# Second result pair moved to GpSimd, and the FFN stage rescheduled over the last trips of the pipelined Flamingo block

A Trainium2 kernel in raw Bass, reviewed for correctness before it was run.

## The reference

~~~python
import numpy as np
import jax
import jax.numpy as jnp
def _softmax(x, axis=-1):
    return jax.nn.softmax(x, axis=axis)
def _gelu(x):
    return jax.nn.gelu(x, approximate=True)
def _silu(x):
    return jax.nn.silu(x)
def _sigmoid(x):
    return jax.nn.sigmoid(x)
def _layernorm(x, axis=-1, eps=1e-05):
    m = jnp.mean(x, axis=axis, keepdims=True)
    v = jnp.var(x, axis=axis, keepdims=True)
    return (x - m) / jnp.sqrt(v + eps)
def _scatter_add(tgt, idx, src, axis=0):
    return tgt.at[idx].add(src)
def _segment_sum(src, seg, n):
    return jax.ops.segment_sum(src, seg, n)
kernel_name = 'mk_flamingo_gated_d1_seqx_r4_bf30a1'
def setup_inputs(seed: int=0):
    np.random.seed(seed)
    _w = jnp.asarray
    def _rec_inputs():
        import jax
        import jax.numpy as jnp
        _rk = jax.random.key(seed)
        x = -0.0003929 + 0.9999 * jax.random.normal(jax.random.fold_in(_rk, 1), (16, 128, 256), jnp.float32)
        _lenS = 128 - jax.random.randint(jax.random.fold_in(_rk, 7), (16,), 0, max(1, 128 // 4) + 1, jnp.int32)
        _lenS2 = 128 - jax.random.randint(jax.random.fold_in(_rk, 8), (16,), 0, max(1, 128 // 4) + 1, jnp.int32)
        _ctx_1024P = jax.random.normal(jax.random.fold_in(_rk, 11), (16, 16, 256), jnp.float32)
        _ctx_1024c = jax.random.dirichlet(jax.random.fold_in(_rk, 511), 0.3 * jnp.ones((16,), jnp.float32), (16, 128))
        _ctx_1024t = jnp.einsum('bsk,bkd->bsd', _ctx_1024c, _ctx_1024P)
        _ctx_1024t = _ctx_1024t * jax.lax.rsqrt(jnp.mean(jnp.square(_ctx_1024t)) + 1e-12) * 0.953939
        ctx_1024 = 2.81802e-05 + 1.00001 * (_ctx_1024t + 0.3 * jax.random.normal(jax.random.fold_in(_rk, 611), (16, 128, 256), jnp.float32))
        _g = jax.random.normal(jax.random.fold_in(_rk, 9001), (2, 1), jnp.float32)
        _g = jnp.sign(_g) * jnp.maximum(jnp.abs(_g), 1.0) + (_g == 0) * 1.0
        g_xattn = _g[0]
        g_ffn = _g[1]
        return (x, ctx_1024, g_xattn, g_ffn)
    x, ctx_1024, g_xattn, g_ffn = _rec_inputs()
    def _L0_xattn_setup():
        import jax, jax.numpy as jnp
        import numpy as np
        WINDOW_SIZE = 20
        NEG_BIG = -100000000.0
        def band_mask(S):
            idx = jnp.arange(S)
            return jnp.where(jnp.abs(idx[:, None] - idx[None, :]) <= WINDOW_SIZE, 0.0, NEG_BIG).astype(jnp.float32)
        key = jax.random.key(seed)
        k1, k2, k3, k4 = jax.random.split(key, 4)
        B, S, Dq, Dk = (8, 512, 256, 256)
        queries = jax.random.normal(k1, (B, S, Dq), dtype=jnp.float32)
        keys = jax.random.normal(k2, (B, S, Dk), dtype=jnp.float32)
        lim = 1.0 / np.sqrt(Dk)
        W_reduce = jax.random.uniform(k3, (Dq, Dk), jnp.float32, -lim, lim)
        b_reduce = jax.random.uniform(k4, (Dq,), jnp.float32, -lim, lim)
        return {'queries': queries, 'keys': keys, 'W_reduce': W_reduce, 'b_reduce': b_reduce}
    _L0_xattn_all = _L0_xattn_setup()
    _L0_xattn_in = {k: v for k, v in _L0_xattn_all.items() if k in ('W_reduce', 'b_reduce')}
    del _L0_xattn_all
    def _L0_ffn_setup():
        import jax, jax.numpy as jnp
        import numpy as np
        FEATURES = 256
        D_IN = 256
        def fp8_gemm_optimized(x, input_scale, kernel, kernel_scale):
            s_in = input_scale[0]
            s_k = kernel_scale[0]
            x_q = (x.astype(jnp.float32) / s_in).astype(jnp.float8_e4m3fn)
            k_q = (kernel.astype(jnp.float32) / s_k).astype(jnp.float8_e4m3fn)
            y = jnp.dot(x_q.astype(jnp.float32), k_q.astype(jnp.float32), preferred_element_type=jnp.float32)
            return y * (s_in * s_k)
        key = jax.random.key(seed)
        kx, kk, kb = jax.random.split(key, 3)
        x = jax.random.normal(kx, (4, 2048, D_IN), dtype=jnp.float32)
        limit = np.sqrt(6.0 / (D_IN + FEATURES)).astype(np.float32)
        kernel = jax.random.uniform(kk, (D_IN, FEATURES), dtype=jnp.float32, minval=-limit, maxval=limit).astype(jnp.bfloat16)
        input_scale = jnp.ones((1,), dtype=jnp.float32)
        kernel_scale = jnp.ones((1,), dtype=jnp.float32)
        bias = jnp.zeros((FEATURES,), dtype=jnp.bfloat16)
        return {'x': x, 'kernel': kernel, 'input_scale': input_scale, 'kernel_scale': kernel_scale, 'bias': bias}
    _L0_ffn_all = _L0_ffn_setup()
    _L0_ffn_in = {k: v for k, v in _L0_ffn_all.items() if k in ('kernel', 'input_scale', 'kernel_scale', 'bias')}
    del _L0_ffn_all
    return {'x': x, 'ctx_1024': ctx_1024, 'g_xattn': g_xattn, 'g_ffn': g_ffn, 'L0_xattn_W_reduce': _L0_xattn_in['W_reduce'], 'L0_xattn_b_reduce': _L0_xattn_in['b_reduce'], 'L0_ffn_kernel': _L0_ffn_in['kernel'], 'L0_ffn_input_scale': _L0_ffn_in['input_scale'], 'L0_ffn_kernel_scale': _L0_ffn_in['kernel_scale'], 'L0_ffn_bias': _L0_ffn_in['bias']}
def reference(x, ctx_1024, g_xattn, g_ffn, L0_xattn_W_reduce, L0_xattn_b_reduce, L0_ffn_kernel, L0_ffn_input_scale, L0_ffn_kernel_scale, L0_ffn_bias):
    import jax
    import jax.numpy as jnp
    def _L0_xattn_ref(queries, keys, W_reduce, b_reduce):
        import jax, jax.numpy as jnp
        import numpy as np
        WINDOW_SIZE = 20
        NEG_BIG = -100000000.0
        def band_mask(S):
            idx = jnp.arange(S)
            return jnp.where(jnp.abs(idx[:, None] - idx[None, :]) <= WINDOW_SIZE, 0.0, NEG_BIG).astype(jnp.float32)
        values = keys
        keys_r = jnp.einsum('bkd,qd->bkq', keys, W_reduce) + b_reduce
        sims = jnp.einsum('bqd,bkd->bqk', queries, keys_r)
        sims = sims + band_mask(queries.shape[1])
        weights = jax.nn.softmax(sims, axis=-1)
        return jnp.einsum('bqk,bkd->bqd', weights, values)
    def _L0_ffn_ref(x, kernel, input_scale, kernel_scale, bias):
        import jax, jax.numpy as jnp
        import numpy as np
        FEATURES = 256
        D_IN = 256
        def fp8_gemm_optimized(x, input_scale, kernel, kernel_scale):
            s_in = input_scale[0]
            s_k = kernel_scale[0]
            x_q = (x.astype(jnp.float32) / s_in).astype(jnp.float8_e4m3fn)
            k_q = (kernel.astype(jnp.float32) / s_k).astype(jnp.float8_e4m3fn)
            y = jnp.dot(x_q.astype(jnp.float32), k_q.astype(jnp.float32), preferred_element_type=jnp.float32)
            return y * (s_in * s_k)
        dtype = jnp.bfloat16
        x = x.astype(dtype)
        orig_shape = x.shape
        x2 = x.reshape(-1, x.shape[-1])
        y = fp8_gemm_optimized(x2, input_scale, kernel, kernel_scale)
        y = y.astype(dtype) + bias
        return y.reshape(orig_shape[:-1] + (FEATURES,))
    x = x + jnp.tanh(g_xattn[0]) * _L0_xattn_ref(_layernorm(x, axis=-1), ctx_1024, L0_xattn_W_reduce, L0_xattn_b_reduce)
    x = x + jnp.tanh(g_ffn[0]) * _L0_ffn_ref(_layernorm(x, axis=-1), L0_ffn_kernel, L0_ffn_input_scale, L0_ffn_kernel_scale, L0_ffn_bias)
    return x
_drawn_inputs = setup_inputs
def setup_inputs(seed=0):
    import zlib
    import numpy as np
    out = dict(_drawn_inputs(seed))
    spreads = {'L0_ffn_bias': (0.0, 0.1)}
    factors = {}
    for name, (base, spread) in spreads.items():
        noise = np.random.default_rng([zlib.crc32(name.encode()), seed]).standard_normal(out[name].shape)
        drawn = base * np.exp(spread * noise) if base else spread * noise
        out[name] = jnp.asarray(drawn.astype(out[name].dtype))
    for name, factor in factors.items():
        out[name] = (out[name] * factor).astype(out[name].dtype)
    return out
~~~

## The kernel before

This version passed the check below.

~~~python
from contextlib import ExitStack
import concourse.bass as bass
from concourse import mybir
F32 = mybir.dt.float32
BF16 = mybir.dt.bfloat16
FP8 = mybir.dt.float8e4
I32 = mybir.dt.int32
ALU = mybir.AluOpType
ACT = mybir.ActivationFunctionType
P = 128
WINDOW = 20
EPS = 1e-5
OUTSIDE = 1e30
ROUND_4_BITS = 1.5 * 2.0 ** 20
E4M3_LEAST_NORMAL = 2.0 ** -6
E4M3_LARGEST_FINITE = 3.4e38 / 464
CHIP_E4M3_LARGEST = 240.0
WARM_UP = 8
def flamingo_block(nc, x, x_t, ctx, ctx_t, w_t, small, ffn_consts, out):
    D = 256
    DC = D // P
    PAIR = 2 * D
    PAIRS = x.shape[1] // PAIR
    NB = 2
    LAST = PAIRS - 1
    ASIDE = LAST - 2
    assert x.shape[0] == P and PAIRS >= 8 and PAIRS % 2 == 0
    with ExitStack() as stack:
        def sb(name, shape, dt=F32):
            return stack.enter_context(nc.sbuf_tensor(name, shape, dt))
        def bank(name, shape, dt=F32):
            return stack.enter_context(nc.psum_tensor(name, shape, dt))
        def sem(name):
            return stack.enter_context(nc.semaphore(name))
        x_sb = sb("x_sb", [P, PAIRS * PAIR])
        ctx_sb = sb("ctx_sb", [P, PAIRS * PAIR])
        ctxt_sb = sb("ctxt_sb", [P, PAIRS * PAIR])
        xt_sb = sb("xt_sb", [P, 2, DC, NB, P])
        keys_sb = sb("keys_sb", [P, 2, DC, NB, P])
        neg_sb = sb("neg_sb", [P, 2, NB, P])
        probs_sb = sb("probs_sb", [P, 2, NB, P])
        probst_sb = sb("probst_sb", [P, 2, NB, P])
        normed_sb = sb("normed_sb", [P, 2, NB, DC, P], BF16)
        quant_sb = sb("quant_sb", [P, 2, NB, DC, P], FP8)
        scaled_sb = sb("scaled_sb", [P, NB, DC * P])
        wide_sb = sb("wide_sb", [P, 2, NB, DC, P], BF16)
        y_sb = sb("y_sb", [P, 2, NB, D], BF16)
        gated_sb = sb("gated_sb", [P, NB * D])
        negmin_sb = sb("negmin_sb", [P, 2, NB])
        rowsum_sb = sb("rowsum_sb", [P, 2, NB])
        recip_sb = sb("recip_sb", [P, 2, NB])
        bn1_sb = sb("bn1_sb", [P, 2, NB, 6])
        mv1_sb = sb("mv1_sb", [P, 2, NB, 2])
        var1_sb = sb("var1_sb", [P, 2, NB])
        rstd1_sb = sb("rstd1_sb", [P, 2, NB])
        bn2_sb = sb("bn2_sb", [P, 2, NB, 6])
        mv2_sb = sb("mv2_sb", [P, 2, NB, 2])
        var2_sb = sb("var2_sb", [P, 2, NB])
        negmean2_sb = sb("negmean2_sb", [P, 2, NB])
        rstd2_sb = sb("rstd2_sb", [P, 2, NB])
        w_sb = sb("w_sb", [P, DC, D])
        wc_sb = sb("wc_sb", [P, DC, D])
        wstat_sb = sb("wstat_sb", [P, DC + 1, 6])
        wmean_sb = sb("wmean_sb", [P, DC + 1, 2])
        small_sb = sb("small_sb", [P, 4 + DC + D])
        scal_sb = small_sb[:, 0:4]
        bcol_sb = small_sb[:, 4:4 + DC]
        brow_sb = small_sb[:, 4 + DC:4 + DC + D]
        bc_sb = sb("bc_sb", [P, DC])
        ffnc_sb = sb("ffnc_sb", [P, (DC + NB) * D], BF16)
        wf_sb = ffnc_sb[:, 0:DC * D]
        bias_sb = ffnc_sb[:, DC * D:(DC + NB) * D].rearrange("p (b f) -> p b f", b=NB)
        wq_sb = sb("wq_sb", [P, DC, D], BF16)
        tanh_sb = sb("tanh_sb", [P, 2])
        inv_sb = sb("inv_sb", [P, 2])
        prod_sb = sb("prod_sb", [P, 1])
        half_sb = sb("half_sb", [P, NB])
        band_sb = sb("band_sb", [P, P])
        ident_sb = sb("ident_sb", [P, P])
        identb_sb = sb("identb_sb", [P, P], BF16)
        is_wide_sb = sb("is_wide_sb", [P, 1], I32)
        wscaled_sb = sb("wscaled_sb", [P, DC * D])
        magic_sb = sb("magic_sb", [P, DC * D])
        rounded_sb = sb("rounded_sb", [P, DC * D], BF16)
        spoil_sb = sb("spoil_sb", [P, DC * D], BF16)
        warm_sb = sb("warm_sb", [P, PAIR], BF16)
        keys_ps = bank("keys_ps", [P, DC, NB * P])
        scores_ps = [bank(f"scores_ps{h}", [P, 512]) for h in range(NB)]
        probst_ps = bank("probst_ps", [P, 4, P])
        attn_ps = [bank(f"attn_ps{h}", [P, 512]) for h in range(NB)]
        normedt_ps = bank("normedt_ps", [P, 2 * NB, DC, P], BF16)
        ffn_ps = bank("ffn_ps", [P, NB, D])
        def normedt_at(p, h):
            if p == LAST and h == 1:
                return scores_ps[1][:, 0:P].bitcast(BF16).rearrange("p (c r) -> p c r", c=DC)
            return normedt_ps[:, h]
        def keys_at(p, o):
            return ffn_ps[:, 0] if p == 0 and o == 1 else keys_ps[:, o, :]
        def ffn_at(p, h):
            return (attn_ps[0], scores_ps[0])[h][:, 0:D] if p == LAST else ffn_ps[:, h, :]
        x_landed = [sem("x_landed0"), sem("x_landed1")]
        xt_landed = [sem("xt_landed0"), sem("xt_landed1")]
        ctx_landed = [sem("ctx_landed0"), sem("ctx_landed1")]
        ctxt_landed = [sem("ctxt_landed0"), sem("ctxt_landed1")]
        w_landed = [sem("w_landed0"), sem("w_landed1")]
        small_landed = sem("small_landed")
        ffn_landed = sem("ffn_landed")
        stored = sem("stored")
        pool_step = sem("pool_step")
        consts_made = sem("consts_made")
        tanh_made = sem("tanh_made")
        scales_made = sem("scales_made")
        wstats_done = sem("wstats_done")
        wmeans_done = sem("wmeans_done")
        w_centred = sem("w_centred")
        b_centred = sem("b_centred")
        zeros_made = sem("zeros_made")
        wide_decided = sem("wide_decided")
        magic_made = sem("magic_made")
        weights_rounded = sem("weights_rounded")
        dve_step = sem("dve_step")
        wq_made = sem("wq_made")
        keys_done = sem("keys_done")
        first_keys_copied = sem("first_keys_copied")
        keys_copied = sem("keys_copied")
        scores_done = sem("scores_done")
        masked = sem("masked")
        probs_done = sem("probs_done")
        probst_done = sem("probst_done")
        probst_copied = sem("probst_copied")
        attn_done = sem("attn_done")
        recip_done = sem("recip_done")
        resid_done = sem("resid_done")
        bn1_done = sem("bn1_done")
        stats1_done = sem("stats1_done")
        var1_done = sem("var1_done")
        rstd1_done = sem("rstd1_done")
        bn2_done = sem("bn2_done")
        stats2_done = sem("stats2_done")
        var2_done = sem("var2_done")
        rstd2_done = sem("rstd2_done")
        var2_last = sem("var2_last")
        normed = sem("normed")
        normedt_done = sem("normedt_done")
        quantized = sem("quantized")
        scaled_done = sem("scaled_done")
        ffn_done = sem("ffn_done")
        y_copied = sem("y_copied")
        y_biased = sem("y_biased")
        result_done = sem("result_done")
        aside_done = sem("aside_done")
        block = stack.enter_context(nc.Block())
        def landed_count(p, parity):
            return (p - parity) * 8 + 16
        def take_magic(link, u, magic):
            link(nc.vector.tensor_scalar(magic.bitcast(I32), u.bitcast(I32), 0x7F800000, None, ALU.bitwise_and))
            return nc.vector.tensor_scalar(magic, magic, E4M3_LEAST_NORMAL, ROUND_4_BITS, ALU.max, ALU.mult)
        def spoil_overflows(link, rounded, zeros_or_nan, out_e4m3):
            link(nc.vector.tensor_scalar(zeros_or_nan, rounded, E4M3_LARGEST_FINITE, 0.0, ALU.mult, ALU.mult))
            return nc.vector.tensor_tensor(out_e4m3, rounded, zeros_or_nan, ALU.add)
        def branch(engine, program):
            engine.wait_ge(wide_decided, 1)
            is_wide = engine.value_load(is_wide_sb[0:1, 0:1], min_val=0, max_val=1)
            with engine.If(is_wide == 0):
                program(False)
            with engine.Else():
                program(True)
        def cols(p, start, size):
            return bass.ds(p * PAIR + start, size)
        @block.sync
        def _(sp):
            def load(p, parity, first=False):
                for dst, src, landed in ((ctxt_sb, ctx_t, ctxt_landed), (x_sb, x, x_landed), (ctx_sb, ctx, ctx_landed)):
                    if not first:
                        sp.wait_ge(landed[parity], landed_count(p - 2, parity))
                    sp.dma_start(dst[:, cols(p, 0, PAIR)], src[:, cols(p, 0, PAIR)]).then_inc(landed[parity], 16)
                    if dst is x_sb and first and p == 0:
                        sp.dma_start(ffnc_sb[:, :], ffn_consts).then_inc(ffn_landed, 16)
                    if dst is ctxt_sb:
                        if first and p == 0:
                            sp.dma_start(small_sb[:, :], small).then_inc(small_landed, 16)
                        if not first:
                            sp.wait_ge(scores_done, (p - 2) * NB + NB)
                        sp.dma_start(xt_sb[:, parity].rearrange("p c b r -> p (c b r)"),
                                     x_t[:, cols(p, 0, PAIR)]).then_inc(xt_landed[parity], 16)
            def store(p):
                if p == ASIDE:
                    sp.wait_ge(aside_done, 2)
                else:
                    sp.wait_ge(result_done, p * NB + (NB if p < ASIDE else 0))
                sp.dma_start(out[:, cols(p, 0, PAIR)], x_sb[:, cols(p, 0, PAIR)]).then_inc(stored, 16)
            def store_last(h):
                sp.wait_ge(result_done, (LAST - 1) * NB + h + 1)
                sp.dma_start(out[:, cols(LAST, h * D, D)], x_sb[:, cols(LAST, h * D, D)]).then_inc(stored, 16)
            def step(i, parity):
                if i + 2 < PAIRS:
                    load(i + 2, parity)
                if i >= 3:
                    store(i - 3)
            for c in range(DC):
                sp.dma_start(w_sb[:, c, :], w_t[:, c * D:(c + 1) * D]).then_inc(w_landed[c], 16)
            load(0, 0, first=True)
            load(1, 1, first=True)
            for i in range(PAIRS):
                step(i, i % 2)
            store(LAST - 1)
            store(ASIDE)
            for h in range(NB):
                store_last(h)
            sp.wait_ge(stored, 16 * (LAST + NB))
        @block.gpsimd
        def _(pool):
            made = [0]
            def link(ins):
                made[0] += 1
                ins.then_inc(pool_step, 1)
                pool.wait_ge(pool_step, made[0])
            link(nc.gpsimd.memset(ident_sb[:, :], 0.0))
            link(nc.gpsimd.affine_select(out=ident_sb[:, :], in_=ident_sb[:, :], compare_op=ALU.not_equal, fill=1.0,
                                         base=0, pattern=[[-1, P]], channel_multiplier=1))
            link(nc.gpsimd.memset(half_sb[:, :], -0.5))
            link(nc.gpsimd.memset(band_sb[:, :], 0.0))
            link(nc.gpsimd.affine_select(out=band_sb[:, :], in_=band_sb[:, :], compare_op=ALU.is_ge, fill=OUTSIDE,
                                         base=WINDOW, pattern=[[-1, P]], channel_multiplier=1))
            link(nc.gpsimd.affine_select(out=band_sb[:, :], in_=band_sb[:, :], compare_op=ALU.is_ge, fill=OUTSIDE,
                                         base=WINDOW, pattern=[[1, P]], channel_multiplier=-1))
            nc.gpsimd.tensor_copy(identb_sb[:, :], ident_sb[:, :]).then_inc(consts_made, 1)
            def rstd1(p, s):
                pool.wait_ge(stats1_done, p * NB + NB)
                nc.gpsimd.tensor_scalar(var1_sb[:, s, :], mv1_sb[:, s, :, 1], 1.0, EPS,
                                        ALU.mult, ALU.add).then_inc(var1_done, 1)
                pool.wait_ge(var1_done, p + 1)
                nc.gpsimd.tensor_tensor(rstd1_sb[:, s, :], var1_sb[:, s, :], half_sb[:, :],
                                        ALU.pow).then_inc(rstd1_done, 1)
            def norm2(p, s):
                pool.wait_ge(stats2_done, p * NB + NB)
                nc.gpsimd.tensor_scalar(var2_sb[:, s, :], mv2_sb[:, s, :, 1], 1.0, EPS,
                                        ALU.mult, ALU.add).then_inc(var2_done, 1)
                nc.gpsimd.tensor_scalar(negmean2_sb[:, s, :], mv2_sb[:, s, :, 0], -1.0, 0.0,
                                        ALU.mult, ALU.add).then_inc(var2_done, 1)
                pool.wait_ge(var2_done, p * 2 + 2)
                nc.gpsimd.tensor_tensor(rstd2_sb[:, s, :], var2_sb[:, s, :], half_sb[:, :],
                                        ALU.pow).then_inc(rstd2_done, 1)
                pool.wait_ge(rstd2_done, p + 1)
                for h in range(NB):
                    nc.gpsimd.tensor_scalar(normed_sb[:, s, h].rearrange("p c r -> p (c r)"), x_sb[:, cols(p, h * D, D)],
                                            negmean2_sb[:, s, h:h + 1], rstd2_sb[:, s, h:h + 1],
                                            ALU.add, ALU.mult).then_inc(normed, 1)
            def step(i, parity):
                if i + 1 < PAIRS:
                    rstd1(i + 1, 1 - parity)
                if i >= 1:
                    norm2(i - 1, 1 - parity)
            pool.wait_ge(small_landed, 16)
            nc.gpsimd.tensor_scalar(is_wide_sb[:, :], scal_sb[:, 2:3], scal_sb[:, 2:3], D / CHIP_E4M3_LARGEST ** 2,
                                    ALU.mult, ALU.is_lt).then_inc(wide_decided, 1)
            def round_weights():
                pool.wait_ge(magic_made, 1)
                nc.gpsimd.tensor_tensor(wscaled_sb[:, :], wscaled_sb[:, :], magic_sb[:, :],
                                        ALU.add).then_inc(weights_rounded, 1)
                pool.wait_ge(weights_rounded, 1)
                nc.gpsimd.tensor_tensor(rounded_sb[:, :], wscaled_sb[:, :], magic_sb[:, :],
                                        ALU.subtract).then_inc(weights_rounded, 1)
            rstd1(0, 0)
            round_weights()
            for i in range(PAIRS):
                step(i, i % 2)
            for h in range(NB):
                pool.wait_ge(var2_last, h + 1)
                nc.gpsimd.tensor_tensor(rstd2_sb[:, LAST % 2, h:h + 1], var2_sb[:, LAST % 2, h:h + 1], half_sb[:, 0:1],
                                        ALU.pow).then_inc(rstd2_done, 1)
            pool.wait_ge(y_biased, ASIDE + 1)
            nc.gpsimd.tensor_scalar(gated_sb[:, :], y_sb[:, ASIDE % 2].rearrange("p b f -> p (b f)"),
                                    tanh_sb[:, 1:2], 0.0, ALU.mult, ALU.add).then_inc(aside_done, 1)
            pool.wait_ge(aside_done, 1)
            xs = x_sb[:, cols(ASIDE, 0, PAIR)]
            nc.gpsimd.tensor_tensor(xs, xs, gated_sb[:, :], ALU.add).then_inc(aside_done, 1)
        @block.scalar
        def _(act):
            nc.scalar.preload_act_table(ACT.Exp)
            act.wait_ge(small_landed, 16)
            nc.scalar.activation(tanh_sb[:, :], scal_sb[:, 0:2], ACT.Tanh).then_inc(tanh_made, 1)
            def copy_keys(p, s):
                for c in range(DC):
                    act.wait_ge(keys_done, p + DC if p != 0 else c + 1)
                    ins = nc.scalar.activation(keys_sb[:, s, c].rearrange("p b k -> p (b k)"), keys_at(p, c),
                                               ACT.Identity, bias=bc_sb[:, c:c + 1])
                    if p == 0:
                        ins.then_inc(first_keys_copied, 1)
                if p > 0:
                    ins.then_inc(keys_copied, 1)
            def softmax(p, s):
                for h in range(NB):
                    act.wait_ge(masked, p * NB + h + 1)
                    nc.scalar.activation(probs_sb[:, s, h], neg_sb[:, s, h], ACT.Exp, bias=negmin_sb[:, s, h:h + 1],
                                         scale=-1.0, accum_out=rowsum_sb[:, s, h:h + 1]).then_inc(probs_done, 1)
            def copy_probst(p, s):
                act.wait_ge(probst_done, p + 1)
                if p == 0:
                    act.wait_ge(tanh_made, 1)
                nc.scalar.activation(probst_sb[:, s], probst_ps[:, 0:NB, :], ACT.Copy,
                                     scale=tanh_sb[:, 0:1]).then_inc(probst_copied, 1)
            def scale_wide(p, h):
                nc.scalar.activation(scaled_sb[:, h], normedt_at(p, h).rearrange("p c r -> p (c r)"), ACT.Copy,
                                     scale=inv_sb[:, 0:1]).then_inc(scaled_done, 1)
            def quantize(p, s, wide):
                act.wait_ge(normedt_done, p + 1)
                if p == 0:
                    act.wait_ge(scales_made, 2)
                if wide:
                    for h in range(NB):
                        scale_wide(p, h)
                    return
                nc.scalar.activation(quant_sb[:, s].rearrange("p b c r -> p (b c r)"),
                                     normedt_ps[:, 0:NB].rearrange("p b c r -> p (b c r)"), ACT.Copy,
                                     scale=inv_sb[:, 0:1], saturate=False).then_inc(quantized, 1)
            def copy_y(p, s):
                act.wait_ge(ffn_done, p + 1)
                if p >= 2:
                    act.wait_ge(result_done, (p - 1) * NB)
                nc.scalar.activation(y_sb[:, s], ffn_ps[:, :, :], ACT.Copy, scale=prod_sb[:, 0:1]).then_inc(y_copied, 1)
            def quantize_last(h, wide):
                act.wait_ge(normedt_done, LAST + h + 1)
                if wide:
                    scale_wide(LAST, h)
                    return
                nc.scalar.activation(quant_sb[:, LAST % 2, h], normedt_at(LAST, h), ACT.Copy,
                                     scale=inv_sb[:, 0:1], saturate=False).then_inc(quantized, 1)
            def copy_y_last(h):
                act.wait_ge(ffn_done, LAST + h + 1)
                act.wait_ge(aside_done, 1)
                nc.scalar.activation(y_sb[:, LAST % 2, h], ffn_at(LAST, h), ACT.Copy,
                                     scale=prod_sb[:, 0:1]).then_inc(y_copied, 1)
            def program(wide):
                def step(i, parity):
                    softmax(i, parity)
                    if i >= 2:
                        quantize(i - 2, parity, wide)
                    copy_probst(i, parity)
                    if i < LAST:
                        copy_keys(i + 1, 1 - parity)
                    if i >= 2:
                        copy_y(i - 2, parity)
                act.wait_ge(b_centred, 1)
                copy_keys(0, 0)
                for i in range(PAIRS):
                    step(i, i % 2)
                quantize(LAST - 1, 1 - LAST % 2, wide)
                copy_y(LAST - 1, 1 - LAST % 2)
                quantize_last(0, wide)
                quantize_last(1, wide)
                for h in range(NB):
                    copy_y_last(h)
            branch(act, program)
        @block.vector
        def _(dve):
            made = [0]
            def link(ins):
                made[0] += 1
                ins.then_inc(dve_step, 1)
                dve.wait_ge(dve_step, made[0])
            def centre_weights():
                for c in range(DC):
                    dve.wait_ge(w_landed[c], 16)
                    nc.vector.bn_stats(wstat_sb[:, c, :], w_sb[:, c, :]).then_inc(wstats_done, 1)
                for c in range(DC):
                    dve.wait_ge(wstats_done, c + 1)
                    nc.vector.bn_aggr(wmean_sb[:, c, :], wstat_sb[:, c, :]).then_inc(wmeans_done, 1)
                for o in range(DC):
                    for c in range(DC):
                        dve.wait_ge(wmeans_done, c + 1)
                        nc.vector.tensor_scalar(wc_sb[:, c, o * P:(o + 1) * P], w_sb[:, c, o * P:(o + 1) * P],
                                                wmean_sb[:, c, 0:1], -1.0,
                                                ALU.subtract, ALU.mult).then_inc(w_centred, 1)
            def centre_bias():
                dve.wait_ge(small_landed, 16)
                link(nc.vector.bn_stats(wstat_sb[:, DC, :], brow_sb))
                link(nc.vector.bn_aggr(wmean_sb[:, DC, :], wstat_sb[:, DC, :]))
                nc.vector.tensor_scalar(bc_sb[:, :], bcol_sb, wmean_sb[:, DC, 0:1], -1.0,
                                        ALU.subtract, ALU.mult).then_inc(b_centred, 1)
            def scales():
                nc.vector.tensor_scalar(prod_sb[:, :], scal_sb[:, 2:3], scal_sb[:, 3:4], None,
                                        ALU.mult).then_inc(scales_made, 1)
                nc.vector.reciprocal(inv_sb[:, :], scal_sb[:, 2:4]).then_inc(scales_made, 1)
            def scale_weights():
                dve.wait_ge(ffn_landed, 16)
                dve.wait_ge(scales_made, 2)
                link(nc.vector.tensor_scalar(wscaled_sb[:, :], wf_sb, inv_sb[:, 1:2], None, ALU.mult))
                take_magic(link, wscaled_sb[:, :], magic_sb[:, :]).then_inc(magic_made, 1)
            def finish_weights():
                dve.wait_ge(weights_rounded, 2)
                spoil_overflows(link, rounded_sb[:, :], spoil_sb[:, :],
                                wq_sb[:, :, :].rearrange("p c f -> p (c f)")).then_inc(wq_made, 1)
            def bn1(p, s, h):
                if h == 0:
                    dve.wait_ge(x_landed[s], landed_count(p, s))
                nc.vector.bn_stats(bn1_sb[:, s, h, :], x_sb[:, cols(p, h * D, D)]).then_inc(bn1_done, 1)
            def aggr1(p, s):
                dve.wait_ge(bn1_done, p * NB + NB)
                for h in range(NB):
                    nc.vector.bn_aggr(mv1_sb[:, s, h, :], bn1_sb[:, s, h, :]).then_inc(stats1_done, 1)
            def mask(p, s):
                dve.wait_ge(rstd1_done, p + 1)
                for h in range(NB):
                    dve.wait_ge(scores_done, p * NB + h + 1)
                    nc.vector.tensor_tensor_reduce(neg_sb[:, s, h], scores_ps[h][:, 0:P], band_sb[:, :],
                                                   rstd1_sb[:, s, h:h + 1], 3e38, ALU.add, ALU.min,
                                                   negmin_sb[:, s, h:h + 1]).then_inc(masked, 1)
            def residual(p, s):
                dve.wait_ge(recip_done, p + 1)
                for h in range(NB):
                    dve.wait_ge(attn_done, p * NB + h + 1)
                    xs = x_sb[:, cols(p, h * D, D)]
                    nc.vector.scalar_tensor_tensor(out=xs, in0=attn_ps[h][:, 0:D], scalar=recip_sb[:, s, h:h + 1], in1=xs,
                                                   op0=ALU.mult, op1=ALU.add).then_inc(resid_done, 1)
            def bn2(p, s, h):
                dve.wait_ge(resid_done, p * NB + h + 1)
                nc.vector.bn_stats(bn2_sb[:, s, h, :], x_sb[:, cols(p, h * D, D)]).then_inc(bn2_done, 1)
            def aggr2(p, s):
                dve.wait_ge(bn2_done, p * NB + NB)
                for h in range(NB):
                    nc.vector.bn_aggr(mv2_sb[:, s, h, :], bn2_sb[:, s, h, :]).then_inc(stats2_done, 1)
            def reciprocal(p, s):
                dve.wait_ge(probs_done, p * NB + NB)
                nc.vector.reciprocal(recip_sb[:, s, :], rowsum_sb[:, s, :]).then_inc(recip_done, 1)
            def add_bias(p, s):
                dve.wait_ge(y_copied, p + 1)
                nc.vector.tensor_tensor(y_sb[:, s], y_sb[:, s], bias_sb, ALU.add).then_inc(y_biased, 1)
            def result(p, s, h):
                dve.wait_ge(y_biased, p + 1 + (h if p == LAST else 0))
                xs = x_sb[:, cols(p, h * D, D)]
                nc.vector.scalar_tensor_tensor(out=xs, in0=y_sb[:, s, h], scalar=tanh_sb[:, 1:2], in1=xs,
                                               op0=ALU.mult, op1=ALU.add).then_inc(result_done, 1)
            def round_wide(p, s, h):
                dve.wait_ge(scaled_done, p * NB + h + 1)
                magic, rounded = magic_sb[:, 0:DC * P], rounded_sb[:, 0:DC * P]
                link(take_magic(link, scaled_sb[:, h], magic))
                link(nc.vector.tensor_tensor(scaled_sb[:, h], scaled_sb[:, h], magic, ALU.add))
                link(nc.vector.tensor_tensor(rounded, scaled_sb[:, h], magic, ALU.subtract))
                ins = spoil_overflows(link, rounded, spoil_sb[:, 0:DC * P],
                                      wide_sb[:, s, h].rearrange("p c r -> p (c r)"))
                if p == LAST or h == NB - 1:
                    ins.then_inc(quantized, 1)
            def variance_last(h):
                s = LAST % 2
                dve.wait_ge(bn2_done, LAST * NB + h + 1)
                nc.vector.bn_aggr(mv2_sb[:, s, h, :], bn2_sb[:, s, h, :]).then_inc(stats2_done, 1)
                dve.wait_ge(stats2_done, LAST * NB + h + 1)
                nc.vector.tensor_scalar(var2_sb[:, s, h:h + 1], mv2_sb[:, s, h, 1:2], EPS, None,
                                        ALU.add).then_inc(var2_last, 1)
            def norm_last(h):
                s = LAST % 2
                dve.wait_ge(rstd2_done, LAST + h + 1)
                nc.vector.tensor_scalar(normed_sb[:, s, h].rearrange("p c r -> p (c r)"), x_sb[:, cols(LAST, h * D, D)],
                                        mv2_sb[:, s, h, 0:1], rstd2_sb[:, s, h:h + 1],
                                        ALU.subtract, ALU.mult).then_inc(normed, 1)
            def finish_last(h):
                s = LAST % 2
                dve.wait_ge(y_copied, LAST + h + 1)
                nc.vector.tensor_tensor(y_sb[:, s, h], y_sb[:, s, h], bias_sb[:, h], ALU.add).then_inc(y_biased, 1)
                result(LAST, s, h)
            def program(wide):
                made[0] = steps_before
                def step(i, parity):
                    other = 1 - parity
                    if i >= 1:
                        residual(i - 1, other)
                    mask(i, parity)
                    if i < LAST:
                        bn1(i + 1, other, 0)
                        bn1(i + 1, other, 1)
                    if i >= 1:
                        bn2(i - 1, other, 0)
                    if i < LAST:
                        aggr1(i + 1, other)
                    if i >= 1:
                        bn2(i - 1, other, 1)
                    reciprocal(i, parity)
                    if i >= 1:
                        aggr2(i - 1, other)
                    if i >= 3:
                        add_bias(i - 3, other)
                        for h in range(NB):
                            result(i - 3, other, h)
                    if i == 0:
                        finish_weights()
                    if wide and i >= 2:
                        for h in range(NB):
                            round_wide(i - 2, parity, h)
                bn1(0, 0, 0)
                bn1(0, 0, 1)
                aggr1(0, 0)
                scale_weights()
                dve.wait_ge(tanh_made, 1)
                dve.wait_ge(consts_made, 1)
                for i in range(PAIRS):
                    step(i, i % 2)
                dve.wait_ge(rstd2_done, LAST - 1)
                dve.wait_ge(normedt_done, LAST - 1)
                residual(LAST, LAST % 2)
                for h in range(NB):
                    bn2(LAST, LAST % 2, h)
                    variance_last(h)
                norm_last(0)
                add_bias(ASIDE, ASIDE % 2)
                norm_last(1)
                if wide:
                    for h in range(NB):
                        round_wide(LAST - 1, 1 - LAST % 2, h)
                add_bias(LAST - 1, 1 - LAST % 2)
                for h in range(NB):
                    result(LAST - 1, 1 - LAST % 2, h)
                for h in range(NB):
                    if wide:
                        round_wide(LAST, LAST % 2, h)
                    finish_last(h)
            nc.vector.memset(warm_sb[:, :].bitcast(F32), 0.0).then_inc(zeros_made, 1)
            centre_weights()
            centre_bias()
            scales()
            steps_before = made[0]
            branch(dve, program)
        @block.tensor
        def _(pe):
            def keys(p, s, o):
                if o == 0:
                    pe.wait_ge(ctxt_landed[s], landed_count(p, s))
                    if p == 1:
                        pe.wait_ge(first_keys_copied, 1)
                    elif p > 1:
                        pe.wait_ge(keys_copied, p - 1)
                for c in range(DC):
                    if p == 0:
                        pe.wait_ge(w_centred, o * DC + c + 1)
                    ins = nc.tensor.matmul(keys_at(p, o), wc_sb[:, c, o * P:(o + 1) * P],
                                           ctxt_sb[:, cols(p, c * NB * P, NB * P)],
                                           start=(c == 0), stop=(c == DC - 1))
                if o == DC - 1 or p == 0:
                    ins.then_inc(keys_done, 1)
            def scores_product(s, h, c):
                return nc.tensor.matmul(scores_ps[h][:, 0:P], xt_sb[:, s, c, h, :], keys_sb[:, s, c, h, :],
                                        start=(c == 0), stop=(c == DC - 1))
            def first_scores():
                pe.wait_ge(xt_landed[0], landed_count(0, 0))
                for c in range(DC):
                    pe.wait_ge(first_keys_copied, c + 1)
                    for h in range(NB):
                        ins = scores_product(0, h, c)
                        if c == DC - 1:
                            ins.then_inc(scores_done, 1)
            def scores(p, s):
                pe.wait_ge(xt_landed[s], landed_count(p, s))
                pe.wait_ge(keys_copied, p)
                pe.wait_ge(masked, p * NB)
                for h in range(NB):
                    for c in range(DC):
                        ins = scores_product(s, h, c)
                    ins.then_inc(scores_done, 1)
            def transpose_probs(p, s):
                pe.wait_ge(probs_done, p * NB + NB)
                if p != 0:
                    pe.wait_ge(probst_copied, p)
                for h in range(NB):
                    ins = nc.tensor.transpose(probst_ps[:, h, :], probs_sb[:, s, h], ident_sb[:, :])
                ins.then_inc(probst_done, 1)
            def attend(p, s):
                pe.wait_ge(ctx_landed[s], landed_count(p, s))
                pe.wait_ge(probst_copied, p + 1)
                if p != 0:
                    pe.wait_ge(resid_done, p * NB)
                for h in range(NB):
                    nc.tensor.matmul(attn_ps[h][:, 0:D], probst_sb[:, s, h], ctx_sb[:, cols(p, h * D, D)],
                                     start=True, stop=True).then_inc(attn_done, 1)
            def transpose_normed(p, s, batches):
                pe.wait_ge(normed, p * NB + batches[-1] + 1)
                if p == LAST and batches[0] == 1:
                    pe.wait_ge(masked, PAIRS * NB)
                elif p != 0:
                    pe.wait_ge(quantized, p)
                for h in batches:
                    for c in range(DC):
                        ins = nc.tensor.transpose(normedt_at(p, h)[:, c, :], normed_sb[:, s, h, c, :], identb_sb[:, :])
                ins.then_inc(normedt_done, 1)
            def ffn(p, s, batches, wide):
                pe.wait_ge(quantized, p + 1 + (batches[0] if p == LAST else 0))
                if p == 0:
                    pe.wait_ge(wq_made, 1)
                elif p < LAST:
                    pe.wait_ge(y_copied, p)
                elif batches[0] == 0:
                    pe.wait_ge(resid_done, LAST * NB + 1)
                else:
                    pe.wait_ge(masked, PAIRS * NB)
                for h in batches:
                    for c in range(DC):
                        ins = nc.tensor.matmul(ffn_at(p, h), (wide_sb if wide else quant_sb)[:, s, h, c, :], wq_sb[:, c, :],
                                               start=(c == 0), stop=(c == DC - 1))
                ins.then_inc(ffn_done, 1)
            def program(wide):
                def step(i, parity):
                    if i == 0:
                        first_scores()
                    else:
                        scores(i, parity)
                    if i < LAST:
                        keys(i + 1, 1 - parity, 0)
                    if i >= 2:
                        transpose_normed(i - 2, parity, range(NB))
                    transpose_probs(i, parity)
                    if i < LAST:
                        keys(i + 1, 1 - parity, 1)
                    if i >= 2:
                        ffn(i - 2, parity, range(NB), wide)
                    attend(i, parity)
                pe.wait_ge(consts_made, 1)
                for i in range(PAIRS):
                    step(i, i % 2)
                transpose_normed(LAST - 1, 1 - LAST % 2, range(NB))
                ffn(LAST - 1, 1 - LAST % 2, range(NB), wide)
                for h in range(NB):
                    transpose_normed(LAST, LAST % 2, [h])
                for h in range(NB):
                    ffn(LAST, LAST % 2, [h], wide)
            pe.wait_ge(zeros_made, 1)
            for _ in range(WARM_UP):
                nc.tensor.matmul(attn_ps[0][:, 0:PAIR], warm_sb[:, 0:P], warm_sb[:, :], start=True, stop=True)
            for o in range(DC):
                keys(0, 0, o)
            branch(pe, program)
def kernel(x, ctx_1024, g_xattn, g_ffn, L0_xattn_W_reduce, L0_xattn_b_reduce, L0_ffn_kernel, L0_ffn_input_scale,
           L0_ffn_kernel_scale, L0_ffn_bias):
    import numpy as np
    import concourse.bacc as bacc
    from concourse.bass_utils import run_bass_kernel_spmd
    x, ctx, w, wf = (np.asarray(a) for a in (x, ctx_1024, L0_xattn_W_reduce, L0_ffn_kernel))
    B, S, D = x.shape
    chunks = D // P
    def rows(a):
        return np.ascontiguousarray(a.transpose(1, 0, 2).reshape(S, B * D))
    def features(a):
        return np.ascontiguousarray(a.reshape(B // 2, 2, S, chunks, P).transpose(4, 0, 3, 1, 2).reshape(P, B * D))
    def across(a):
        return np.broadcast_to(np.asarray(a), (P, a.shape[0]))
    arrays = {
        "x": rows(x),
        "x_t": features(x),
        "ctx": rows(ctx),
        "ctx_t": features(ctx),
        "w_t": np.ascontiguousarray(w.T.reshape(chunks, P, D).transpose(1, 0, 2).reshape(P, chunks * D)),
        "small": np.concatenate([*(across(a) for a in (g_xattn, g_ffn, L0_ffn_input_scale, L0_ffn_kernel_scale)),
                                 np.asarray(L0_xattn_b_reduce).reshape(chunks, P).T, across(L0_xattn_b_reduce)], axis=1),
        "ffn_consts": np.concatenate([wf.reshape(chunks, P, D).transpose(1, 0, 2).reshape(P, chunks * D),
                                      across(L0_ffn_bias), across(L0_ffn_bias)], axis=1),
    }
    nc = bacc.Bacc("TRN2", target_bir_lowering=False, num_devices=1)
    args = [nc.dram_tensor(f"in_{name}", a.shape, mybir.dt.from_np(a.dtype), kind="ExternalInput").ap()
            for name, a in arrays.items()]
    out = nc.dram_tensor("out", (S, B * D), F32, kind="ExternalOutput").ap()
    flamingo_block(nc, *args, out)
    r = run_bass_kernel_spmd(nc, [{f"in_{name}": a for name, a in arrays.items()}], core_ids=[0])
    got = r.results[0]["out"]
    return np.ascontiguousarray(got.reshape(S, B, D).transpose(1, 0, 2))
~~~

## The change

The change gives GpSimd the final gated addition of two pairs, `LAST - 4` and `LAST - 2`, where it formerly took only the latter, so VectorE has less to do near the end. It also leaves trip `LAST - 1` free of FFN work and runs the FFN of pairs `LAST - 3` and `LAST - 2` in trip `LAST`, as given by `ffn_pairs`, so that attention of the last pairs comes sooner. `results_of_dve` recomputes the counts on `result_done`, and `aside_done` now counts two steps for each pair set aside.

~~~diff
--- before.py
+++ after.py
@@ -22,9 +22,9 @@
     PAIR = 2 * D
     PAIRS = x.shape[1] // PAIR
     NB = 2
     LAST = PAIRS - 1
-    ASIDE = LAST - 2
+    ASIDE = (LAST - 4, LAST - 2)
     assert x.shape[0] == P and PAIRS >= 8 and PAIRS % 2 == 0
     with ExitStack() as stack:
         def sb(name, shape, dt=F32):
             return stack.enter_context(nc.sbuf_tensor(name, shape, dt))
@@ -151,8 +151,12 @@
         aside_done = sem("aside_done")
         block = stack.enter_context(nc.Block())
         def landed_count(p, parity):
             return (p - parity) * 8 + 16
+        def results_of_dve(p):
+            return NB * (p + 1 - sum(a <= p for a in ASIDE))
+        def ffn_pairs(i):
+            return {LAST: (LAST - 3, LAST - 2), LAST - 1: ()}.get(i, (i - 2,) if i >= 2 else ())
         def take_magic(link, u, magic):
             link(nc.vector.tensor_scalar(magic.bitcast(I32), u.bitcast(I32), 0x7F800000, None, ALU.bitwise_and))
             return nc.vector.tensor_scalar(magic, magic, E4M3_LEAST_NORMAL, ROUND_4_BITS, ALU.max, ALU.mult)
         def spoil_overflows(link, rounded, zeros_or_nan, out_e4m3):
@@ -183,15 +187,15 @@
                             sp.wait_ge(scores_done, (p - 2) * NB + NB)
                         sp.dma_start(xt_sb[:, parity].rearrange("p c b r -> p (c b r)"),
                                      x_t[:, cols(p, 0, PAIR)]).then_inc(xt_landed[parity], 16)
             def store(p):
-                if p == ASIDE:
-                    sp.wait_ge(aside_done, 2)
+                if p in ASIDE:
+                    sp.wait_ge(aside_done, 2 * ASIDE.index(p) + 2)
                 else:
-                    sp.wait_ge(result_done, p * NB + (NB if p < ASIDE else 0))
+                    sp.wait_ge(result_done, results_of_dve(p))
                 sp.dma_start(out[:, cols(p, 0, PAIR)], x_sb[:, cols(p, 0, PAIR)]).then_inc(stored, 16)
             def store_last(h):
-                sp.wait_ge(result_done, (LAST - 1) * NB + h + 1)
+                sp.wait_ge(result_done, results_of_dve(LAST - 1) + h + 1)
                 sp.dma_start(out[:, cols(LAST, h * D, D)], x_sb[:, cols(LAST, h * D, D)]).then_inc(stored, 16)
             def step(i, parity):
                 if i + 2 < PAIRS:
                     load(i + 2, parity)
@@ -203,9 +207,9 @@
             load(1, 1, first=True)
             for i in range(PAIRS):
                 step(i, i % 2)
             store(LAST - 1)
-            store(ASIDE)
+            store(ASIDE[-1])
             for h in range(NB):
                 store_last(h)
             sp.wait_ge(stored, 16 * (LAST + NB))
         @block.gpsimd
@@ -245,13 +249,23 @@
                 for h in range(NB):
                     nc.gpsimd.tensor_scalar(normed_sb[:, s, h].rearrange("p c r -> p (c r)"), x_sb[:, cols(p, h * D, D)],
                                             negmean2_sb[:, s, h:h + 1], rstd2_sb[:, s, h:h + 1],
                                             ALU.add, ALU.mult).then_inc(normed, 1)
+            def result_aside(p):
+                n = 2 * ASIDE.index(p)
+                pool.wait_ge(y_biased, p + 1)
+                nc.gpsimd.tensor_scalar(gated_sb[:, :], y_sb[:, p % 2].rearrange("p b f -> p (b f)"),
+                                        tanh_sb[:, 1:2], 0.0, ALU.mult, ALU.add).then_inc(aside_done, 1)
+                pool.wait_ge(aside_done, n + 1)
+                xs = x_sb[:, cols(p, 0, PAIR)]
+                nc.gpsimd.tensor_tensor(xs, xs, gated_sb[:, :], ALU.add).then_inc(aside_done, 1)
             def step(i, parity):
                 if i + 1 < PAIRS:
                     rstd1(i + 1, 1 - parity)
                 if i >= 1:
                     norm2(i - 1, 1 - parity)
+                if i - 3 == ASIDE[0]:
+                    result_aside(ASIDE[0])
             pool.wait_ge(small_landed, 16)
             nc.gpsimd.tensor_scalar(is_wide_sb[:, :], scal_sb[:, 2:3], scal_sb[:, 2:3], D / CHIP_E4M3_LARGEST ** 2,
                                     ALU.mult, ALU.is_lt).then_inc(wide_decided, 1)
             def round_weights():
@@ -268,14 +282,9 @@
             for h in range(NB):
                 pool.wait_ge(var2_last, h + 1)
                 nc.gpsimd.tensor_tensor(rstd2_sb[:, LAST % 2, h:h + 1], var2_sb[:, LAST % 2, h:h + 1], half_sb[:, 0:1],
                                         ALU.pow).then_inc(rstd2_done, 1)
-            pool.wait_ge(y_biased, ASIDE + 1)
-            nc.gpsimd.tensor_scalar(gated_sb[:, :], y_sb[:, ASIDE % 2].rearrange("p b f -> p (b f)"),
-                                    tanh_sb[:, 1:2], 0.0, ALU.mult, ALU.add).then_inc(aside_done, 1)
-            pool.wait_ge(aside_done, 1)
-            xs = x_sb[:, cols(ASIDE, 0, PAIR)]
-            nc.gpsimd.tensor_tensor(xs, xs, gated_sb[:, :], ALU.add).then_inc(aside_done, 1)
+            result_aside(ASIDE[1])
         @block.scalar
         def _(act):
             nc.scalar.preload_act_table(ACT.Exp)
             act.wait_ge(small_landed, 16)
@@ -315,10 +324,12 @@
                                      normedt_ps[:, 0:NB].rearrange("p b c r -> p (b c r)"), ACT.Copy,
                                      scale=inv_sb[:, 0:1], saturate=False).then_inc(quantized, 1)
             def copy_y(p, s):
                 act.wait_ge(ffn_done, p + 1)
-                if p >= 2:
-                    act.wait_ge(result_done, (p - 1) * NB)
+                if p - 2 in ASIDE:
+                    act.wait_ge(aside_done, 2 * ASIDE.index(p - 2) + 1)
+                elif p >= 2:
+                    act.wait_ge(result_done, results_of_dve(p - 2))
                 nc.scalar.activation(y_sb[:, s], ffn_ps[:, :, :], ACT.Copy, scale=prod_sb[:, 0:1]).then_inc(y_copied, 1)
             def quantize_last(h, wide):
                 act.wait_ge(normedt_done, LAST + h + 1)
                 if wide:
@@ -327,21 +338,24 @@
                 nc.scalar.activation(quant_sb[:, LAST % 2, h], normedt_at(LAST, h), ACT.Copy,
                                      scale=inv_sb[:, 0:1], saturate=False).then_inc(quantized, 1)
             def copy_y_last(h):
                 act.wait_ge(ffn_done, LAST + h + 1)
-                act.wait_ge(aside_done, 1)
+                act.wait_ge(aside_done, 3)
                 nc.scalar.activation(y_sb[:, LAST % 2, h], ffn_at(LAST, h), ACT.Copy,
                                      scale=prod_sb[:, 0:1]).then_inc(y_copied, 1)
             def program(wide):
                 def step(i, parity):
                     softmax(i, parity)
-                    if i >= 2:
-                        quantize(i - 2, parity, wide)
+                    for p in ffn_pairs(i)[:1]:
+                        quantize(p, p % 2, wide)
                     copy_probst(i, parity)
                     if i < LAST:
                         copy_keys(i + 1, 1 - parity)
-                    if i >= 2:
-                        copy_y(i - 2, parity)
+                    for p in ffn_pairs(i)[:1]:
+                        copy_y(p, p % 2)
+                    for p in ffn_pairs(i)[1:]:
+                        quantize(p, p % 2, wide)
+                        copy_y(p, p % 2)
                 act.wait_ge(b_centred, 1)
                 copy_keys(0, 0)
                 for i in range(PAIRS):
                     step(i, i % 2)
@@ -440,8 +454,11 @@
                 ins = spoil_overflows(link, rounded, spoil_sb[:, 0:DC * P],
                                       wide_sb[:, s, h].rearrange("p c r -> p (c r)"))
                 if p == LAST or h == NB - 1:
                     ins.then_inc(quantized, 1)
+            def round_wide_pair(p):
+                for h in range(NB):
+                    round_wide(p, p % 2, h)
             def variance_last(h):
                 s = LAST % 2
                 dve.wait_ge(bn2_done, LAST * NB + h + 1)
                 nc.vector.bn_aggr(mv2_sb[:, s, h, :], bn2_sb[:, s, h, :]).then_inc(stats2_done, 1)
@@ -477,17 +494,20 @@
                         bn2(i - 1, other, 1)
                     reciprocal(i, parity)
                     if i >= 1:
                         aggr2(i - 1, other)
+                    if wide and i == LAST:
+                        round_wide_pair(LAST - 3)
                     if i >= 3:
                         add_bias(i - 3, other)
-                        for h in range(NB):
-                            result(i - 3, other, h)
+                        if i - 3 not in ASIDE:
+                            for h in range(NB):
+                                result(i - 3, other, h)
                     if i == 0:
                         finish_weights()
-                    if wide and i >= 2:
-                        for h in range(NB):
-                            round_wide(i - 2, parity, h)
+                    if wide:
+                        for p in ffn_pairs(i)[-1:]:
+                            round_wide_pair(p)
                 bn1(0, 0, 0)
                 bn1(0, 0, 1)
                 aggr1(0, 0)
                 scale_weights()
@@ -501,13 +521,12 @@
                 for h in range(NB):
                     bn2(LAST, LAST % 2, h)
                     variance_last(h)
                 norm_last(0)
-                add_bias(ASIDE, ASIDE % 2)
+                add_bias(LAST - 2, LAST % 2)
                 norm_last(1)
                 if wide:
-                    for h in range(NB):
-                        round_wide(LAST - 1, 1 - LAST % 2, h)
+                    round_wide_pair(LAST - 1)
                 add_bias(LAST - 1, 1 - LAST % 2)
                 for h in range(NB):
                     result(LAST - 1, 1 - LAST % 2, h)
                 for h in range(NB):
@@ -603,16 +622,20 @@
                     else:
                         scores(i, parity)
                     if i < LAST:
                         keys(i + 1, 1 - parity, 0)
-                    if i >= 2:
-                        transpose_normed(i - 2, parity, range(NB))
+                    for p in ffn_pairs(i)[:1]:
+                        transpose_normed(p, p % 2, range(NB))
                     transpose_probs(i, parity)
                     if i < LAST:
                         keys(i + 1, 1 - parity, 1)
-                    if i >= 2:
-                        ffn(i - 2, parity, range(NB), wide)
+                    for p in ffn_pairs(i)[:1]:
+                        ffn(p, p % 2, range(NB), wide)
+                    for p in ffn_pairs(i)[1:]:
+                        transpose_normed(p, p % 2, range(NB))
                     attend(i, parity)
+                    for p in ffn_pairs(i)[1:]:
+                        ffn(p, p % 2, range(NB), wide)
                 pe.wait_ge(consts_made, 1)
                 for i in range(PAIRS):
                     step(i, i % 2)
                 transpose_normed(LAST - 1, 1 - LAST % 2, range(NB))
~~~

## The check

The check is the build for the chip, then a run in the instruction-level simulator with its race detector on. The run must end, and the outputs must be finite and agree with the reference within bounds. The ways it can end:

A. it passes
B. a data race: two accesses to the same memory (SBUF, PSUM or DRAM) that nothing orders, a PSUM bank conflict among them
C. a semaphore race: a wait that different increments can meet, or an increment or clear that is not ordered with a wait and can change what the wait sees
D. deadlock or hang: instructions wait on each other for ever, whether the build finds the cycle, the simulator stops, or the run times out
E. NaN or inf turns up in an output or on the way
F. wrong values: finite, but they differ from the reference by more than the check allows
G. a read of memory that was never written or still holds another tile's data, or an access out of bounds
H. the build refuses the kernel: no space, an operand or instruction that the hardware rules do not allow, or a check of the builder such as low-precision accumulation
I. the chip stops the program with an error

## The review, before the run

The shapes give PAIRS = 8, LAST = 7 and ASIDE = (3, 5). `ffn_pairs` yields pairs 0 to 3 in trips 2 to 5, nothing in trip 6, and pairs 4 and 5 in trip 7. Pairs 6 and 7 follow the loop. The input scale is 1, so `is_wide` is 0 and the narrow branch runs.

**Counts, found safe**
- `result_done`: VectorE finishes pairs 0, 1, 2, 4, 6, 7, reaching 2, 4, 6, 8, 10, 12. `results_of_dve` gives 6 for pair 2, 8 for pair 4 and 10 for pair 6. `store_last` waits for 11 and 12.
- `aside_done`: GpSimd alone raises it, 1 and 2 for pair 3, then 3 and 4 for pair 5. `store(3)` waits for 2, `store(5)` for 4, `copy_y(5)` for 1 and `copy_y_last` for 3.
- `y_biased`: `add_bias` still runs in pair order, so `p + 1` means 4 and 6 in `result_aside`.

**Progress, found safe**
- In trip 7, TensorE runs scores(7), transpose_normed(4), transpose_probs(7), ffn(4), transpose_normed(5), attend(7), ffn(5).
- ScalarE runs softmax(7), quantize(4), copy_probst(7), copy_y(4), quantize(5), copy_y(5). Each wait is met by earlier work.
- VectorE's `add_bias(4)` needs `y_copied` 5, which needs ffn(4). In the wide branch, `round_wide_pair(LAST - 3)` stands before it. No cycle appears.

**Buffers, found safe**
- `normedt_ps`: transpose_normed(5) waits for `quantized` 5, so quantize(4) has read the bank.
- `ffn_ps`: ffn(5) waits for `y_copied` 5.
- `quant_sb`: transposes still follow the previous pair's FFN on TensorE, so `normedt_done` covers reuse.
- `y_sb`: copy_y(4) waits for 6, copy_y(5) for `aside_done` 1 and copy_y(6) for 8.
- `gated_sb`: its two uses are in GpSimd program order, with self-waits on later instructions (`var2_done`) between them.
- `x_sb` of pair 3: its residual, statistics and normalisation all precede `y_biased` 4.

**The doubtful place: `normed_sb`**

`normed_sb` has two halves. GpSimd's `norm2(p)` writes half `p % 2`, and TensorE's `transpose_normed(p)` reads it. `norm2(p)` must therefore come after transpose_normed(p-2), yet it has no wait on `normedt_done`. Its only cross-engine wait is `pool.wait_ge(stats2_done, p * NB + NB)`.

In the old schedule, transpose_normed(p-2) ran in TensorE trip p, before attend(p). The order was carried by attend(p), `attn_done`, residual(p), bn2, aggr2 and `stats2_done`.

Now transpose_normed(4) has moved to trip 7, after attend(6). `norm2(6)` writes half 0, the half that transpose still reads. Everything behind `stats2_done` 14 is:
- residual(6), waiting for `attn_done` 14: attend(6), in trip 6, too early.
- mask(7), waiting for `scores_done` 16: scores(7), immediately before `transpose_normed(p, p % 2, range(NB))` in program order.
- reciprocal(7), waiting for `probs_done` 16: softmax(7), which ScalarE runs before quantize(4).
- aggr2(6), which VectorE issues before `add_bias(4)`, the first wait that would imply the transpose had finished.

GpSimd's own new wait, `y_biased` 4, reaches back only to scores(6) in trip 6. No path thus leads from transpose_normed(4)'s reads to norm2(6)'s writes. The timing probably favours the transpose, so values may be right, but that is no ordering. VectorE's `dve.wait_ge(normedt_done, LAST - 1)` protects the other half, for pair 7 only.

norm2(5) against transpose_normed(3) remains ordered by attend(5). The fault is confined to pair 6, and `norm2` with p = 6 deserves the least trust. A wait there for `normedt_done` of at least p - 1 would close it without a cycle.

Numerics: the work moved to GpSimd is the same multiply and add already used for pair 5. No new uninitialised read, shape or operand form appears.

Chances: A 11%, B 81%, C 3%, D 2%, E 0.5%, F 1%, G 0.5%, H 0.5%, I 0.5%.

Forecast: B

## The result

The version failed with a data race.

~~~text
RaceCondition: Single-core race (core 0)
WRITE(normed_sb) without proper synchronization with prior op READ(normed_sb) which is PE instruction #133, but this WRITE is only synchronized with PE instructions through #132.
Prior Instruction I-1542 :  PE Matmult wait:S[quantized]>=4 out=[dt.bfloat16@normedt_ps_set:[[1024, 128], [1, 128]]] in=[dt.bfloat16@identb_sb_set:[[128, 128], [1, 128]], dt.bfloat16@normed_sb_set:[[1024, 128], [1, 128]]] start_tensor_calc=True stop_tensor_calc=True is_transpose=True tile_size=(128, 128) tile_position=(0, 0) 
Current Instruction I-248 :  PL TensorScalarPtr wait:S[rstd2_done]>=7 out=[dt.bfloat16@normed_sb_set:[[1024, 128], [1, 256]]] in=[dt.float32@x_sb_set+3072:[[4096, 128], [1, 256]], dt.float32@negmean2_sb_set:[[4, 128], [1, 1]], dt.float32@rstd2_sb_set:[[4, 128], [1, 1]]] op0=AluOpType.add reverse0=False op1=AluOpType.mult reverse1=False apply_transpose=False is_tensor_scalar_addr=False is_scalar_tensor_tensor=False is_tensor_tensor_scan=False negate_second_output=False  update:S[normed]++1
~~~

## The repair

A later version passed the same check. Against the failing version:

~~~diff
--- before.py
+++ after.py
@@ -237,6 +237,8 @@
                 nc.gpsimd.tensor_tensor(rstd1_sb[:, s, :], var1_sb[:, s, :], half_sb[:, :],
                                         ALU.pow).then_inc(rstd1_done, 1)
             def norm2(p, s):
+                if p == LAST - 1:
+                    pool.wait_ge(normedt_done, p - 1)
                 pool.wait_ge(stats2_done, p * NB + NB)
                 nc.gpsimd.tensor_scalar(var2_sb[:, s, :], mv2_sb[:, s, :, 1], 1.0, EPS,
                                         ALU.mult, ALU.add).then_inc(var2_done, 1)
~~~

## Why

**The two accesses.** `normed_sb` has two halves, chosen by the parity of the pair. `norm2(p)` on GpSimd writes half `p % 2`, and `transpose_normed(p)` on TensorE reads it, so `norm2(6)` must follow `transpose_normed(4)`. Both use half 0.

The message names this pair.
- The read waits for `S[quantized]>=4`, which is `pe.wait_ge(quantized, p)` with p = 4. Its `normed_sb` operand starts at offset 0, the first transpose of pair 4.
- The write waits for `S[rstd2_done]>=7`, which is `pool.wait_ge(rstd2_done, p + 1)` with p = 6. Its input `x_sb_set+3072` is 6 × 512, the first half of pair 6.

**The lost order.** `norm2` has no wait on TensorE's reads. Its wait on other engines is `pool.wait_ge(stats2_done, p * NB + NB)`.

Before the change, `transpose_normed(4)` ran in TensorE trip 6, ahead of `attend(6)`. The order travelled through `attn_done`, `residual(6)`, `bn2`, `aggr2(6)` and `stats2_done`.

The new table entries `{LAST: (LAST - 3, LAST - 2), LAST - 1: ()}` move that transpose to trip 7, after `attend(6)`. The chain then ends before the read.

**The numbers.** TensorE matmuls and transposes, in program order:
- The warm-up issues 8, and `keys(0, …)` issues 4: 12.
- Trips 0 and 1 issue 12 each: 36.
- Trips 2 to 5 issue 20 each: 116.
- Trip 6, now without FFN work, issues 12: 128.
- In trip 7, `scores(7)` issues 4: 132.

Number 133 is the first transpose of pair 4, as in the message. "Through #132" also fits. VectorE issues `mask(7)`, which waits for `scores_done` 16, before `aggr2(6)`, so `stats2_done` 14 covers `scores(7)` and nothing after it. In the narrow branch, the first VectorE wait that covers the transpose is in `add_bias(4)`, which comes after `aggr2(6)`.

**The repair.** It adds two lines at the head of `norm2`:

`if p == LAST - 1:`
`pool.wait_ge(normedt_done, p - 1)`

For p = 6 the wait is for 5. TensorE alone raises `normedt_done`, once for each of pairs 0 to 4, on the last transpose of the pair. The value 5 therefore means that every transpose of pair 4 is complete, and both halves h of the write come after it.

This is a real ordering at the place of the fault, so it cures the race and does not just quiet the checker. The passing run bears it out.

No cycle arises. `transpose_normed(4)` needs `normed` 10 and `quantized` 4, both from earlier work. `scores(7)` before it needs `masked` 14, and nothing there waits for `norm2(6)`.

The limit to `p == LAST - 1` suffices. Pairs 2 to 5 still have the earlier transpose before `attend(p)`, and pairs 0 and 1 have no earlier transpose to wait for. Pair 7 is normalised on VectorE behind `dve.wait_ge(normedt_done, LAST - 1)`. Every line of the repair belongs to the cure.

**Not settled.** The runs do not show whether any value was wrong. The missing order is the same in both branches. Undoing only the move of pair 4's FFN, with GpSimd still finishing two pairs, is not run.

## On a chip

The fault is possible on a chip: if GpSimd overwrote the half early, the transpose would take pair 6's normalised rows for pair 4 and the output would be wrong without an error. This rests on the code and on the Trainium skill, page "Trainium Architecture — The Big Picture", which says that the engines run in parallel and synchronise only through semaphores. No chip run is shown, and the long chain of work between `scores(7)` and the write may hide the fault in practice.

## The review in hindsight

The review chose the right letter and the right pair of accesses. The deciding step was to ask what had carried the order of `normed_sb` when `norm2` had no wait of its own, and to find that it was the place of `transpose_normed(p-2)` ahead of `attend(p)`. It then listed what lies behind `stats2_done` 14 and found that it reaches `scores(7)`, "immediately before" the transpose. The tool's "through #132" agrees with that.

The wait it proposed, `normedt_done` of at least p - 1 in `norm2` with p = 6, is the repair that passed.

One wording holds for the narrow branch only: `add_bias(4)` as "the first wait that would imply the transpose had finished". In the wide branch, `round_wide_pair(LAST - 3)` comes earlier, but still after `aggr2(6)`, so the conclusion is the same.

## What to carry to other kernels

When a change moves a reader to a later trip, look up every writer that reuses the reader's buffer and name the semaphore that holds that writer back. The order may have come only from the reader standing ahead of some other instruction on its engine, and it can vanish with the move although neither the reader's nor the writer's wait was edited. Trace the writer's wait back to the last instruction it covers on the reader's engine and compare that with the reader's new place. If it falls short, or if that engine does not finish its instructions in program order, let the writer wait on the reader's own completion semaphore, with the count worked out for that trip.
